# A change to a kernel

A Trainium2 kernel in raw Bass. Each change is traced through the code before it is run; then its result is given, and at the end why.

## The inputs

From the reference program:

~~~python
kernel_name = 'mk_perceiver_d2_seqx_r8_5d47d2'
~~~

The reference program's inputs, by name, type and shape:

~~~text
x: float32 [2, 128, 256]
ctx_2048: float32 [2, 2048, 256]
itok_BxS_0_1023: int32 [2, 128]
L0_xattn_W_kvc: float32 [256, 64]
L0_xattn_W_dq: float32 [256, 96]
L0_xattn_W_uq: float32 [96, 2048]
L0_xattn_W_qr: float32 [96, 1024]
L0_xattn_W_uk: float32 [64, 2048]
L0_xattn_W_kr: float32 [64, 64]
L0_xattn_W_uv: float32 [64, 2048]
L0_xattn_W_o: float32 [2048, 256]
L0_attn_W_in: float32 [1024, 256]
L0_attn_conv_w: float32 [512, 4]
L0_attn_conv_b: float32 [512]
L0_attn_W_x: float32 [160, 512]
L0_attn_W_dt: float32 [512, 128]
L0_attn_b_dt: float32 [512]
L0_attn_A_log: float32 [512, 16]
L0_attn_Dp: float32 [512]
L0_attn_W_out: float32 [256, 512]
L0_ffn_W1: float32 [1024, 256]
L0_ffn_W2: float32 [256, 1024]
L1_xattn_Wq: float32 [256, 256]
L1_xattn_bq: float32 [256]
L1_xattn_Wkv: float32 [256, 512]
L1_xattn_bkv: float32 [512]
L1_xattn_Wp: float32 [256, 256]
L1_xattn_bp: float32 [256]
L1_attn_weight_qkv: float32 [768, 256]
L1_attn_weight_out: float32 [256, 256]
L1_ffn_router_weight: float32 [8, 256]
L1_ffn_sh_gate: float32 [1024, 256]
L1_ffn_sh_up: float32 [1024, 256]
L1_ffn_sh_down: float32 [256, 1024]
L1_ffn_r_gate: float32 [128, 256]
L1_ffn_r_up: float32 [128, 256]
L1_ffn_r_down: float32 [256, 128]
~~~

## The kernel

This version passes the check below. Parts that the changes do not touch are left out, as marked.

~~~python
from contextlib import ExitStack
import concourse.bass as bass
from concourse import mybir
ALU = mybir.AluOpType
ACT = mybir.ActivationFunctionType
AX = mybir.AxisListType
F32 = mybir.dt.float32
BF16 = mybir.dt.bfloat16
F16 = mybir.dt.float16
U8 = mybir.dt.uint8
I32 = mybir.dt.int32
P = 128
B, L, D = 2, 128, 256
T = B * L
CH = D // P
NKEY = 2048
KEYS = B * NKEY
# ... lines 18 to 20 left out
H = 16
HD, KVC, QC, R = 128, 64, 96, 64
LOOKBACK = 8
WIN = LOOKBACK + 1
GQ = P // H
NG = T // GQ
# ... lines 27 to 30 left out
DI, DS, DC, DR = 512, 16, 4, 128
ET = DI // P
S3 = 3 * 2 * DS
LP = L + DC - 1
FF = 1024
FT = FF // P
HW = D // H
PAIRS = H // 2
CK = 512
CT = CK // P
NC = KEYS // CK
# ... lines 42 to 44 left out
E = 8
# ... lines 46 to 50 left out
W2 = CH * FF + FT * D
W3 = 2 * (CH * D + D) + CH * 3 * D + CH * D + 2 * CH * (FF + P) + (FT + 1) * D + CH * E
ARENA = 40400
# ... lines 54 to 64 left out
        self.engine, self.semaphore, self.n, self.off = engine, semaphore, 0, 0
# ... lines 66 to 69 left out
def perceiver_kernel(nc, x_d, seg_d, segrep_d, ctx_d, ctxT_d, rope_d, cst_d, w0a_d, w0q_d, w0b_d, w1_d, w2_d, w3_d, fill_d, out_d):
    with ExitStack() as ctx:
        def sb(name, shape, dt=F32):
            return ctx.enter_context(nc.sbuf_tensor(name, shape, dt))
        def sem(name):
            return ctx.enter_context(nc.semaphore(name))
# ... lines 76 to 79 left out
        ident, back = cst[:, 0:128], cst[:, 128:129]
# ... lines 81 to 87 left out
        xnT = sb("xnT", [P, CH, T])
# ... lines 89 to 93 left out
        spare = sb("spare", [P, 1])
        w1 = sb("w1", [P, W1])
        vrow = sb("vrow", [P, PAIRS, KT * 2 * HW], F16)
        arena = sb("arena", [P, ARENA])
# ... lines 98 to 163 left out
        kvg = take([NG, KVC])
        phase()
        krow = take([B, WIN, 2 * KVC])
# ... lines 167 to 170 left out
        def part(n):
            taken[0] += n
            return w1[:, taken[0] - n:taken[0]]
        w_in = part(CH * 2 * DI).rearrange("p (c n) -> p c n", c=CH)
        w_x = part(ET * (DR + S3)).rearrange("p (c n) -> p c n", c=ET)
        w_dt = part(DI)
        w_out = part(ET * D).rearrange("p (c n) -> p c n", c=ET)
        conv_at = taken[0]
        conv_w = part(ET * DC).rearrange("p (t k) -> p t k", t=ET)
        conv_b, b_dt, dskip = part(ET), part(ET), part(ET)
        a_log = part(ET * DS).rearrange("p (t s) -> p t s", t=ET)
        w_kv = part(CH * 2 * D).rearrange("p (c n) -> p c n", c=CH)
        b_k, b_v = part(D), part(CH)
        assert taken[0] == W1
        phase()
        xpad = take([ET, B, LP])
        zT = take([ET * T])
        acc = take([ET, T])
        th = take([ET * T])
        xc = take([ET * T])
        dtT = take([T])
        bcT = take([T], rows=S3)
        delta = take([ET, T])
        u = take([ET, T])
        aneg = take([ET, DS])
        dA = take([2, ET, T])
        dbx = take([2, ET, T])
        hst = take([2, ET * T])
# ... lines 199 to 204 stand in the diff
        kmx = take([CT * H])
        krs = take([CT * H])
        ksc = take([NC * CT * H])
        tq = take([CT * H, HW])
# ... lines 209 to 217 left out
        vT = take([CH, KEYS])
        vmx = take([CH, NC + 1])
        vsc = sb("vsc", [P, CH])
        vrs = take([CH])
        ksT = take([NC // 2, P])
# ... lines 223 to 229 left out
        assert at[0] <= w2_at
        phase()
        s_sb = [take([KEYS]), arena[:, w2_at:w2_at + KEYS], w1[:, 0:KEYS]]
# ... lines 233 to 244 left out
        w3_at = cx_at
# ... lines 246 to 250 left out
        w3a = at[0] - w3_at
# ... lines 252 to 293 left out
        pe_step = sem("pe_step")
# ... lines 295 to 308 left out
        kc_sb = sem("kc_sb")
        st_kv = sem("st_kv")
        ld_kvg = sem("ld_kvg")
        ld_w1 = sem("ld_w1")
# ... lines 313 to 315 left out
        dbx_ready = sem("dbx_ready")
        hc_made = sem("hc_made")
        ld_b = [sem(f"ld_b{k}") for k in range(4)]
        c_ps = sem("c_ps")
        acc_read = sem("acc_read")
        k_scaled = sem("k_scaled")
        kmx_made = sem("kmx_made")
# ... lines 323 to 328 stand in the diff
        kT_sb = sem("kT_sb")
        ks_ps = sem("ks_ps")
        ksT_sb = sem("ksT_sb")
        st_ks = sem("st_ks")
# ... lines 333 to 340 left out
        dt_sb = sem("dt_sb")
        st_bc = sem("st_bc")
        ld_w3a = sem("ld_w3a")
# ... lines 344 to 358 left out
        delta_ready = sem("delta_ready")
        u_ready = sem("u_ready")
# ... lines 361 to 388 left out
        v_sb = sem("v_sb")
        v_ps = sem("v_ps")
        xz = sem("xz")
        xz_sb = sem("xz_sb")
        conv = sem("conv")
        tanh_made = sem("tanh_made")
        z_gate = sem("z_gate")
        aneg_ready = sem("aneg_ready")
        dlin_abs = sem("dlin_abs")
        sp_ln = sem("sp_ln")
# ... lines 399 to 428 left out
        xc_ready = sem("xc_ready")
# ... lines 430 to 439 left out
        act_chain = sem("act_chain")
        ks_scr = dram("ks_scr", (H, KEYS), F32)
        kv_scr = dram("kv_scr", (T, WIN, KVC), F32)
        bc_scr = dram("bc_scr", (DS, 2, T), F32)
# ... lines 444 to 450 stand in the diff
            sp.dma_start(xres[:, :, :], x_d).then_inc(ld_x, 16)
            sp.dma_start(cst[:, :], cst_d).then_inc(ld_cst, 16)
            sp.dma_start(seg_i[:, :], seg_d).then_inc(ld_seg, 16)
            sp.dma_start(w0a[:, 0:HALF_A], w0a_d[:, 0:HALF_A]).then_inc(ld_w0a[0], 16)
            sp.dma_start(w0q[:, :], w0q_d).then_inc(ld_w0q, 16)
            sp.dma_start(w0a[:, HALF_A:W0A], w0a_d[:, HALF_A:W0A]).then_inc(ld_w0a[1], 16)
            sp.dma_start(segg_i[:, :], segrep_d).then_inc(ld_segg, 16)
            sp.wait_ge(got_rope[1], 16)
            columns_d = ctxT_d.rearrange("p (c k) -> p c k", c=CH)
            for b in range(B):
# ... lines 461 to 476 stand in the diff
                    sp.wait_ge(dbx_ready, n - 3)
                sp.dma_start(bcb[:, n % 4, :], bc_scr[n:n + 1, 0, :].partition_broadcast(P).rearrange("p o t -> p (o t)"))\
                  .then_inc(ld_b[n % 4], 16)
            sp.dma_start(w2[:, :], w2_d).then_inc(ld_w2, 16)
            sp.dma_start(arena[:, w3_at:w3_at + w3a], w3_d[:, 0:w3a]).then_inc(ld_w3a, 16)
            sp.wait_ge(dt_sb, 2)
            sp.dma_start(bc_scr.rearrange("s a t -> a s t"), bcT[0:2 * DS, :]).then_inc(st_bc, 16)
            sp.wait_ge(st_bc, 16)
            for n in range(DS):
                inputs(n)
            sp.wait_ge(th_done, 2)
            sp.dma_start(p8.rearrange("p a n -> p (a n)").bitcast(F32), fill_d.partition_broadcast(P).rearrange("p o n -> p (o n)"))\
              .then_inc(ld_p8, 16)
            sp.wait_ge(ksT_sb, 1)
            for a in range(2 * CT):
                sp.dma_start(ks_scr.rearrange("h (j a p) -> a h j p", a=2 * CT, p=P)[a], ksT[a * H:(a + 1) * H, :, :])\
                  .then_inc(st_ks, 16)
            sp.wait_ge(st_ks, 16 * 2 * CT)
            def head_scales(h):
                sp.dma_start(ksb[h % 2], ks_scr[h:h + 1, :].partition_broadcast(P).rearrange("p o k -> p (o k)"))\
                  .then_inc(ld_ks[h % 2], 16)
            head_scales(0)
            sp.wait_ge(vq_ready, 4)
            sp.dma_start(w3b, w3_d[:, w3a:W3]).then_inc(ld_w3b, 16)
            sp.wait_ge(vr_tr, 8)
            head_scales(1)
            for h in range(2, H):
                sp.wait_ge(s_read, 8 * (h - 2) + 8)
                head_scales(h)
            for b in range(B):
                sp.wait_ge(y_ready, b + 1)
                sp.dma_start(out_d[:, b, :], xres[:, b, :]).then_inc(st_out, 16)
            sp.wait_ge(st_out, 16 * B)
        @block.gpsimd
        def _(pool):
            pool.memset(spare[:, :], 0.0).then_inc(half, 1)
# ... lines 513 to 524 left out
            for b in range(B):
                pool.indirect_dma_start(rrow[:, b, :], None, rope_d, bass.IndirectOffsetOnAxis(ap=idx[:, B + b:B + b + 1], axis=0))\
                    .then_inc(got_rope[b], 16)
# ... lines 528 to 533 stand in the diff
            pool.wait_ge(bk3_part, 1)
            pool.tensor_tensor(rest3[0:S3, :], b_k[0:S3, :], bk3[0:S3, :], ALU.subtract).then_inc(bk3_part, 1)
            pool.wait_ge(bk3_part, 2)
            pool.tensor_copy(bk3[2 * DS:4 * DS, :], rest3[2 * DS:4 * DS, :]).then_inc(bk3_ready, 1)
            pool.tensor_copy(bk3[4 * DS:S3, :], rest3[4 * DS:S3, :]).then_inc(bk3_part, 1)
            pool.wait_ge(bk3_part, 3)
            pool.tensor_tensor(rest3[4 * DS:S3, :], rest3[4 * DS:S3, :], bk3[4 * DS:S3, :], ALU.subtract).then_inc(bk3_part, 1)
# ... lines 541 to 546 stand in the diff
                    .then_inc(ksc_made, 1)
            root(1, 0)
            scales_of(0)
            root(1, 1)
            scales_of(1)
            pool.wait_ge(dt_sb, 2)
            pool.tensor_copy(c3[0:S3, :], bcT[0:S3, :]).then_inc(c3_part, 1)
            pool.wait_ge(c3_part, 1)
            pool.tensor_tensor(rest3[0:S3, :], bcT[0:S3, :], c3[0:S3, :], ALU.subtract).then_inc(c3_part, 1)
            pool.wait_ge(c3_part, 2)
            pool.tensor_copy(c3[2 * DS:4 * DS, :], rest3[2 * DS:4 * DS, :]).then_inc(c3_ready, 1)
            pool.tensor_copy(c3[4 * DS:S3, :], rest3[4 * DS:S3, :]).then_inc(c3_part, 1)
            pool.wait_ge(c3_part, 3)
            pool.tensor_tensor(rest3[4 * DS:S3, :], rest3[4 * DS:S3, :], c3[4 * DS:S3, :], ALU.subtract).then_inc(c3_part, 1)
            pool.wait_ge(c3_part, 4)
            pool.tensor_copy(c3[4 * DS:S3, :], rest3[4 * DS:S3, :]).then_inc(c3_ready, 1)
            pool.wait_ge(c3_ready, 2)
            def input_of(i, s):
                n = 2 * i + s
                pool.wait_ge(ld_b[n % 4], 16 * (n // 4) + 16)
                if i:
                    pool.wait_ge(h_ready, 2 * i)
                pool.tensor_tensor(dbx[:, s], u[:, :, :], bcb[:, n % 4, :].unsqueeze(1).broadcast_to([P, ET, T]), ALU.mult)\
                    .then_inc(dbx_ready, 1)
            def sum_of(i):
                pool.wait_ge(hc_made, 2 * i + 2)
# ... lines 573 to 583 stand in the diff
                    scales_of(i + 2)
                input_of(i + 1, 1)
                sum_of(i)
# ... lines 587 to 591 left out
            def exponent(u):
# ... lines 593 to 597 left out
                pool.tensor_scalar(mx2[:, slot:slot + 1], mx1[:, slot:slot + 1], chunk[3], -1.0, ALU.max, ALU.mult).then_inc(mx_all, 1)
                pool.wait_ge(mx_all, 2 * u + 2)
                pool.tensor_scalar(nb[:, slot:slot + 1], mx2[:, slot:slot + 1], LN255, None, ALU.add).then_inc(nb_ready, 1)
            def query_columns(h):
                pool.tensor_scalar(qz[h // 8][:, h % 8, :], qT2[:, h // 8, :], hmask[:, h % 8:h % 8 + 1], None, ALU.mult)\
                    .then_inc(qz_pool, 1)
            for b in range(B):
                pool.wait_ge(qT_sb, b + 1)
                pool.tensor_scalar(qz[0][:, 0, b * L:(b + 1) * L], qT2[:, 0, b * L:(b + 1) * L], hmask[:, 0:1], None, ALU.mult)\
                    .then_inc(qz_pool, 1)
            query_columns(1)
            for unit in range(UNITS):
                exponent(unit)
                if unit == 2:
                    pool.wait_ge(ld_w3a, 16)
                    for c in range(CH):
                        pool.tensor_scalar(w_p[:, c, :], w_p[:, c, :], vsc[:, c:c + 1], None, ALU.mult).then_inc(wp_scaled, 1)
                    for b in range(B):
                        pool.tensor_tensor(xres[:, b, :], xres[:, b, :], b_p[:, :], ALU.add).then_inc(wp_scaled, 1)
# ... lines 617 to 623 left out
        def _(act):
# ... lines 625 to 631 left out
            act.activation(identb[:, :], ident, ACT.Copy).then_inc(identb_ready, 1)
            act.activation(selb[:, :], selector, ACT.Copy).then_inc(identb_ready, 1)
# ... lines 634 to 636 left out
            act.activation(w_qall[0:QC, :, KVC:2 * KVC], w_qr[0:QC, :, :], ACT.Copy).then_inc(wq_made, 1)
# ... lines 638 to 640 left out
            act.wait_ge(pe_step, QLAT)
            act.activation(q_cT[0:QC, :], bank(7, 0, T, 0, QC), ACT.Copy).then_inc(qlat_sb, 1)
# ... lines 643 to 645 left out
            act.wait_ge(pe_step, WABS)
# ... lines 647 to 658 left out
            def key_rows(b):
                for n in range(3 * b, 3 * b + 3):
                    act.wait_ge(kpr, n + 1)
                    act.activation(krow[:, b, 3 * (n % 3):3 * (n % 3) + 3, 0:KVC],
                                   bank(6 + n % 2, 0, 3 * P).rearrange("p (j k) -> p j k", j=3)[:, :, 0:KVC], ACT.Copy)\
                       .then_inc(kc_sb, 1)
            def key_cat(b):
                for n in range(3 * b, 3 * b + 3):
                    act.wait_ge(kt_tr, n + 1)
                    act.activation(kcat[:, b, 3 * (n % 3):3 * (n % 3) + 3, :],
                                   bank(2 + n % 2, 0, 3 * P).rearrange("p (j k) -> p j k", j=3), ACT.Copy).then_inc(kt_sb, 1)
# ... lines 670 to 680 left out
            def mean(b, c):
                act.wait_ge(ld_cT, 16 * B * CH)
                keys = vT[:, c, b * NKEY:(b + 1) * NKEY]
                act.activation(keys, keys, ACT.Copy, accum_out=mT[:, CH * b + c:CH * b + c + 1]).then_inc(means, 1)
            key_cat(0)
            key_rows(1)
# ... lines 687 to 694 left out
            def prob_columns(n):
                act.wait_ge(pt_tr, n + 1)
                act.activation(pT[0:GK1, 4 * n:4 * n + 4, :], bank(2 + n % 2, 0, 512, 0, GK1)
                               .rearrange("p (g r) -> p g r", g=4), ACT.Copy).then_inc(pt_sb, 1)
            def latent_columns(n):
                act.wait_ge(pv0, n + 1)
                act.activation(oT.rearrange("k p (g i) -> k g p i", i=GQ)[:, 8 * n:8 * n + 8],
                               bank(4 + n % 2, 0, 512).rearrange("k (g p i) -> k g p i", g=8, p=PAIRS), ACT.Copy).then_inc(ot_sb, 1)
            for n in range(2):
                prob_columns(n)
            act.wait_ge(pe_step, MLAT)
            for b in range(B):
                act.activation(kvg[0:1, b * GB:(b + 1) * GB, :], bank(7, b * KVC, KVC, 0, 1).unsqueeze(1)
                               .broadcast_to([1, GB, KVC]), ACT.Copy, scale=1.0 / NKEY).then_inc(kvm_ready, 1)
            for n in range(2, 4):
                prob_columns(n)
# ... lines 711 to 723 stand in the diff
                act.wait_ge(k_scaled, i + 1)
                link(act.activation(tq_f, tq_f, ACT.Identity, bias=cst[:, 274:275]))
                if i:
                    act.wait_ge(kt_ps, i)
                act.activation(kint.rearrange("p t d -> p (t d)"), tq_f, ACT.Identity, bias=cst[:, 315:316]).then_inc(kint_ready, 1)
            def key_columns(i):
                act.wait_ge(kt_ps, i + 1)
                act.activation(kT[:, :, i * CK:(i + 1) * CK], bank(4, 0, 512).bitcast(BF16).rearrange("r (c k) -> r c k", c=CH),
                               ACT.Copy).then_inc(kT_sb, 1)
# ... lines 733 to 760 stand in the diff
            for t in range(ET):
# ... lines 762 to 774 stand in the diff
                for t in range(ET):
                    ins = act.activation(dA[:, s, t, :].rearrange("p (b l) -> p b l", b=B)[:, :, 1:L],
                                         delta[:, t, :].rearrange("p (b l) -> p b l", b=B)[:, :, 1:L], ACT.Exp,
                                         scale=aneg[:, t, 2 * i + s:2 * i + s + 1])
# ... lines 779 to 787 stand in the diff
                decay(i + 1, 1)
                if i + 2 < NC:
# ... lines 790 to 795 stand in the diff
                v = vT[:, n // 2, (n % 2) * KEYS // 2:(n % 2 + 1) * KEYS // 2]
                act.activation(v, v, ACT.Identity, bias=cst[:, 274:275], scale=vrs[:, n // 2:n // 2 + 1]).then_inc(v_round, 1)
            act.wait_ge(vsc_ready, 1)
# ... lines 799 to 804 left out
            for n in range(4):
                act.wait_ge(ff_q, n + 1)
                act.activation(aT[:, 2 * n:2 * n + 2, :], hq[:, 2 * n:2 * n + 2, :], ACT.Gelu_apprx_tanh, scale=0.1)\
                   .then_inc(ff_a, 1)
            columns(3, 0)
            act.activation(spare[:, :], spare[:, :], ACT.Exp)
            def value_rows(n):
                m, q = n // 4, n % 4
                act.wait_ge(vr_tr, n + 1)
                act.activation(vrow.rearrange("k p (t n) -> k t p n", n=2 * HW)[:, 8 * q:8 * q + 8, 4 * m:4 * m + 4, :],
                               bank(6 - n % 2, 0, 512).bitcast(BF16).rearrange("k (t p n) -> k t p n", t=8, p=4), ACT.Copy)\
                   .then_inc(vr_sb, 1)
            def query_columns(b):
                act.wait_ge(pe_step, (Q_TR0, Q_TR1)[b])
                act.activation(qT2[:, :, b * L:(b + 1) * L], bank((4, 7)[b], 0, L).bitcast(BF16).rearrange("r (c q) -> r c q", c=CH),
                               ACT.Copy).then_inc(qT_sb, 1)
# ... lines 821 to 828 left out
            def probabilities(u):
# ... lines 830 to 833 left out
                if u < LAST:
                    act.activation(out8[:, :, 0], s_sb[u % 3], ACT.Exp,
                                   bias=nb[:, u % 3:u % 3 + 1], accum_out=zall[:, u:u + 1]).then_inc(p_ready, 1)
                    return
                for k, z in enumerate((zall[:, u:u + 1], zlast[:, 0:1], zlast[:, 1:2])):
                    keys = (slice(0, NKEY), slice(NKEY, NKEY * 3 // 2), slice(NKEY * 3 // 2, KEYS))[k]
                    act.activation(out8[:, keys, 0], s_sb[u % 3][:, keys], ACT.Exp,
                                   bias=nb[:, u % 3:u % 3 + 1], accum_out=z).then_inc(p_ready, 1)
            def columns16(u, c):
# ... lines 843 to 846 left out
                act.activation(ptr[:, c, :].bitcast(F32), bank(4 + n % 3, 0, 512), ACT.Copy).then_inc(ptr_sb[1], 1)
# ... lines 848 to 855 left out
            for b in range(B):
                act.wait_ge(pe_step, (ON_TR0, ON_TR1)[b])
# ... lines 858 to 861 left out
            act.wait_ge(pe_step, VALUE0_MADE)
            act.activation(orow[:, 0, :], bank(5, 0, D), ACT.Copy).then_inc(oa_first, 1)
            act.wait_ge(pe_step, Q_MADE)
            act.activation(q1[:, :], bank(2, 0, D), ACT.Copy, scale=HW ** -0.5).then_inc(q1_sb, 1)
            def self_columns(b):
                act.wait_ge(pe_step, (OA_TR0, OA_TR1)[b])
# ... lines 868 to 870 left out
            act.activation(e2[:, :, :], s2[:, :, :], ACT.Exp).then_inc(e2_ready, 1)
# ... lines 872 to 876 left out
            act.activation(te[:, :, :], te[:, :, :], ACT.Exp).then_inc(te_ready, 1)
            for k in range(FT + 1):
# ... lines 879 to 881 left out
                act.activation(tg[:, k % 2, :], bank(k % 4, 0, T), ACT.Tanh, scale=0.5).then_inc(moe_t, 1)
        @block.vector
        def _(dve):
            link = Chain(dve, dve_chain)
            def normalise(k, arrive=None, apart=False):
# ... lines 887 to 890 left out
                for b in range(B):
# ... lines 892 to 899 left out
                    dve.tensor_scalar(ln_ve[:, b:b + 1], ln_mv[:, b, 1:2], EPS, None, ALU.add).then_inc(ln_var, 1)
# ... lines 901 to 909 left out
            for b in range(B):
                ins = dve.tensor_scalar(idx[:, b:b + 1], base[:, b:b + 1], float(b * NKEY), None, ALU.add)
            ins.then_inc(idx_ready, 1)
# ... lines 913 to 934 left out
            for n in range(6):
# ... lines 936 to 938 left out
                dve.wait_ge(kc_sb, n + 1)
# ... lines 940 to 946 left out
                ins = dve.tensor_tensor(r[:, 1, :, R // 2:R], raw[:, :, 0:R // 2], angles[:, :, R + R // 2:2 * R], ALU.mult)
                ins.then_inc(kr_ps, 1)
                dve.wait_ge(kr_ps, n + 1)
                dve.tensor_tensor(krow[:, b, 3 * f:3 * f + 3, KVC:2 * KVC], r[:, 0], r[:, 1], ALU.add).then_inc(kr_sb, 1)
            def largest_scores(b):
# ... lines 952 to 954 left out
                dve.tensor_tensor(s, s, m.unsqueeze(2).broadcast_to([P, GB, GK1]), ALU.subtract).then_inc(sc_ready, 1)
            def probabilities_of(b):
                s, m = sc[:, b * GB:(b + 1) * GB, :], mx[:, b * GB:(b + 1) * GB]
                dve.wait_ge(sc_exp, b + 1)
                link(dve.tensor_reduce(m, s, AX.X, ALU.add))
                link(dve.reciprocal(m, m))
                dve.tensor_tensor(s, s, m.unsqueeze(2).broadcast_to([P, GB, GK1]), ALU.mult).then_inc(probs, 1)
            for n in range(8):
                dve.wait_ge(scored, n + 1)
                dve.tensor_tensor(sc[:, 4 * n:4 * n + 4, 1:GK1], bank(n % 2, 0, 4 * GK).rearrange("p (g k) -> p g k", g=4),
                                  mask[:, 4 * n:4 * n + 4, 1:GK1], ALU.add).then_inc(sc_ps, 1)
# ... lines 966 to 973 left out
            def key_maxima(i):
                dve.wait_ge(k_ps, i + 1)
                if i:
                    dve.wait_ge(ksc_made, i)
                dve.tensor_reduce(kmx[:, :], raw_keys(i), AX.X, ALU.max, apply_absolute_value=True).then_inc(kmx_made, 1)
            def scaled_keys(i):
                dve.wait_ge(ksc_made, i + 1)
                link(dve.reciprocal(krs[:, :], ksc[:, i * CT * H:(i + 1) * CT * H]))
                if i:
# ... lines 983 to 989 stand in the diff
                ins = dve.tensor_tensor(xres[:, b, :], bank(b, 0, D), xres[:, b, :], ALU.add)
                if b == B - 1:
                    ins.then_inc(mla_done, 1)
                    dve.wait_ge(mla_done, 1)
# ... lines 994 to 1046 stand in the diff
                dve.wait_ge(dA_ready, 2 * i + s + 1)
                dve.wait_ge(dbx_ready, 2 * i + s + 1)
                dve.tensor_tensor_scan(hst[:, s, :], dA[:, s].rearrange("p t n -> p (t n)"),
                                       dbx[:, s].rearrange("p t n -> p (t n)"), 0.0, ALU.mult, ALU.add).then_inc(h_ready, 1)
            def read_out(i, s):
# ... lines 1052 to 1055 left out
                dve.tensor_tensor(hc[:, s], hst[:, s, :].rearrange("p (t n) -> p t n", t=ET),
                                  bank(5, s * T, T).unsqueeze(1).broadcast_to([P, ET, T]), ALU.mult).then_inc(hc_made, 1)
            for i in range(NC):
                scan(i, 0)
                scan(i, 1)
                read_out(i, 0)
                if i + 2 < NC:
                    key_maxima(i + 2)
# ... lines 1064 to 1075 stand in the diff
                                               in1=zT[:, n * 512:(n + 1) * 512], op0=ALU.mult, op1=ALU.mult).then_inc(gated, 1)
            def integer_values(n):
                half = slice((n % 2) * KEYS // 2, (n % 2 + 1) * KEYS // 2)
                dve.wait_ge(v_round, n + 1)
                dve.tensor_scalar(vqb[:, n // 2, half], vT[:, n // 2, half], MAGIC, QMAX, ALU.subtract, ALU.min).then_inc(vq_ready, 1)
            integer_values(0)
            def mixed(b):
                dve.wait_ge(added_out, MIX_OUT + b + 1)
                dve.tensor_tensor(xres[:, b, :], bank(2 + b, 0, D), xres[:, b, :], ALU.add).then_inc(res_added, 1)
# ... lines 1085 to 1088 left out
            for n in range(4):
                h2 = hq[:, 2 * n:2 * n + 2, :].rearrange("p m t -> p (m t)")
                dve.wait_ge(ff_h, n + 1)
                link(dve.tensor_scalar(h2, bank(n, 0, 512), 10.0, 32767.0, ALU.mult, ALU.min))
                link(dve.tensor_scalar(h2, h2, -32768.0, MAGIC, ALU.max, ALU.add))
# ... lines 1094 to 1099 left out
            def fed(b):
                dve.wait_ge(added_out, FF_OUT + b + 1)
                dve.tensor_tensor(xres[:, b, :], bank(4 + b, 0, D), xres[:, b, :], ALU.add).then_inc(res_added, 1)
                dve.wait_ge(res_added, B + b + 1)
            normalise(3, fed, apart=True)
            def integer_queries(b):
                dve.wait_ge(pe_step, (Q_PS0, Q_PS1)[b])
# ... lines 1107 to 1119 left out
            def maxima(u, c):
# ... lines 1121 to 1127 left out
                keys = slice(c * 1024, (c + 1) * 1024)
# ... lines 1129 to 1131 left out
            def columns16(u, c):
# ... lines 1133 to 1136 left out
                dve.tensor_scalar(ptr[:, c, :], bank(4 + n % 3, 0, 512).bitcast(F16), -1024.0, None, ALU.add).then_inc(ptr_sb[0], 1)
# ... lines 1138 to 1156 left out
            for b in range(B):
                ins = dve.tensor_tensor(onrm[:, b, :].rearrange("q (h d) -> q h d", d=HW),
                                        bank(7, 0, 512).rearrange("q (h b d) -> q b h d", h=H, b=B)[:, b],
                                        rz.rearrange("q (h b) -> q b h", b=B)[:, b].unsqueeze(2).broadcast_to([P, H, HW]), ALU.mult).then_inc(on_rows, 1)
# ... lines 1161 to 1166 left out
            dve.wait_ge(pe_step, KEYS_MADE)
# ... lines 1168 to 1172 left out
            dve.tensor_tensor(s2[:, :, :], s2[:, :, :], m2.unsqueeze(1).broadcast_to([P, 2, H]), ALU.subtract).then_inc(e2_arg, 1)
# ... lines 1174 to 1177 left out
            dve.wait_ge(pe_step, VALUES_MADE)
            dve.wait_ge(oa_first, 1)
            for m in range(2):
                ins = dve.tensor_tensor(pv2[:, m, :].rearrange("p (h d) -> p h d", d=HW),
# ... lines 1182 to 1185 left out
            dve.tensor_tensor(orow[:, 1, :], pv2[:, 0, :], pv2[:, 1, :], ALU.add).then_inc(oa_rows, 1)
# ... lines 1187 to 1190 left out
            dve.wait_ge(pe_step, LOGITS)
            for b in range(B):
                ins = dve.max(top[:, b, :], bank(7, b * E, E))
            link(ins)
            dve.tensor_tensor(te[:, :, :], top[:, :, 0:2], top[:, :, 0:1].broadcast_to([P, B, 2]), ALU.subtract).then_inc(te_arg, 1)
# ... lines 1196 to 1207 left out
            for b in range(B):
                ins = dve.scalar_tensor_tensor(out=xres[:, b, :], in0=bank(6, b * D, D), scalar=comb[:, b:b + 1], in1=xres[:, b, :],
# ... lines 1210 to 1215 left out
        def _(pe):
# ... lines 1217 to 1269 left out
            def project_keys(b):
                pe.wait_ge(gt_sb, 5 * b + 5)
                for n in range(3 * b, 3 * b + 3):
                    if n >= 2:
                        pe.wait_ge(kc_sb, n - 1)
# ... lines 1275 to 1280 left out
            def turned_keys(b):
                for n in range(3 * b, 3 * b + 3):
                    pe.wait_ge(kc_sb, n + 1)
# ... lines 1284 to 1350 left out
            for b in range(B):
                for c in range(CH):
                    mm = pe.matmul(bank(7, b * KVC, KVC, 0, 1), mT[:, CH * b + c:CH * b + c + 1], w_kcat[:, c, 0:KVC],
                                   start=(c == 0), stop=(c == CH - 1))
            mm.then_inc(pe_step, 1)
            prob_columns(2)
            prob_columns(3)
            def keys(i):
                if i > 1:
                    pe.wait_ge(k_scaled, i)
                k_at = 2 if i else 6
                for a in range(2):
                    pe.matmul(bank(k_at + a, 0, 2 * D), selb[0:S3, 0:1].broadcast_to([S3, P]),
                              bk3[0:S3, :].unsqueeze(1).broadcast_to([S3, 2, D]),
                              start=True, stop=False, skip_group_check=True)
                    for t in range(2):
                        for c in range(CH):
                            k = (2 * a + t) * P
                            mm = pe.matmul(bank(k_at + a, t * D, D), vT[:, c, i * CK + k:i * CK + k + P], w_kv[:, c, 0:D],
# ... lines 1370 to 1379 stand in the diff
                pe.wait_ge(kint_ready, i + 1)
                if i:
                    pe.wait_ge(kT_sb, i)
                for c in range(CH):
# ... lines 1384 to 1387 left out
            pe.wait_ge(ld_kvg, 16 * WIN)
# ... lines 1389 to 1394 left out
            pe.wait_ge(ld_w1, 16)
            keys(0)
            for n in range(4, 8):
                prob_columns(n)
            weighted_latents(2)
            weighted_latents(3)
# ... lines 1401 to 1423 stand in the diff
            for t in range(ET):
                mm = pe.matmul(bank(5 + t // 2, (t % 2) * T, T), w_dt[:, t * P:(t + 1) * P], dtT[:, :], start=True, stop=True)
            mm.then_inc(pe_step, 1)
            pe.wait_ge(kT_sb, 1)
            for c in range(ET):
# ... lines 1429 to 1436 stand in the diff
            for n in range(2):
                mm = pe.matmul(bank(6 + n, 0, 512), ident, hc[:, 0].rearrange("p t n -> p (t n)")[:, n * 512:(n + 1) * 512],
                               start=True, stop=True)
            mm.then_inc(skip_read, 1)
            pe.wait_ge(dt_sb, 2)
            def read_rows(i):
                if i:
                    pe.wait_ge(hc_made, 2 * i)
                for s in range(2):
                    n = DS + 2 * i + s
                    mm = pe.matmul(bank(5, s * T, T), selb[0:S3, n:n + 1].broadcast_to([S3, P]), c3[0:S3, :],
                                   start=True, stop=True)
                mm.then_inc(c_ps, 1)
            def sum_of(i, s, rows):
                pe.wait_ge(hc_made, 2 * i + s + 1)
                for n in range(2):
                    mm = pe.matmul(bank(6 + n, 0, 512), ident, rows[:, n * 512:(n + 1) * 512],
                                   start=False, stop=True, skip_group_check=True)
                return mm
            def first_sum(i):
                sum_of(i, 0, hc[:, 0].rearrange("p t n -> p (t n)")).then_inc(hc_used[0], 1)
# ... lines 1458 to 1465 stand in the diff
                    values_of(i + 2, 1)
                first_sum(i)
                read_rows(i + 1)
            pe.wait_ge(kT_sb, NC)
            for j in range(NC // 2):
                mm = pe.transpose(bank(4, j * P, P), ksc[:, j * P:(j + 1) * P], ident)
            mm.then_inc(ks_ps, 1)
            pe.wait_ge(hc_used[1], NC)
            sum_of(NC - 2, 1, th)
            first_sum(NC - 1)
            pe.wait_ge(hc_made, 2 * NC)
            for n in range(2):
                pe.matmul(bank(6 + n, 0, 512), ident, hc[:, 1].rearrange("p t n -> p (t n)")[:, n * 512:(n + 1) * 512],
                          start=False, stop=True, skip_group_check=True).then_inc(th_done, 1)
            pe.wait_ge(k_scaled, NC)
            for b in range(B):
                for t in range(ET):
                    if b == 0:
                        pe.wait_ge(gated, t // 2 + 1)
                    mm = pe.matmul(bank(2 + b, 0, D), acc[:, t, b * L:(b + 1) * L], w_out[:, t, :],
                                   start=(t == 0), stop=(t == ET - 1))
# ... lines 1487 to 1493 left out
            pe.wait_ge(v_sb, 2 * NC)
# ... lines 1495 to 1509 left out
            pe.wait_ge(ld_w3a, 16)
            for b in range(B):
                pe.matmul(bank(2 + b, 0, D), ones[0:1, 0:P], b_q[0:1, :], start=True, stop=False, skip_group_check=True)
            def queries(b):
# ... lines 1514 to 1517 left out
                mm.then_inc(pe_step, 1)
# ... lines 1519 to 1530 left out
            def query_columns(b):
# ... lines 1532 to 1535 left out
                mm.then_inc(pe_step, 1)
# ... lines 1537 to 1712 left out
def kernel(**inputs):
# ... lines 1714 to 1746 left out
    w1 = np.concatenate([
# ... lines 1748 to 1779 left out
~~~

## The check

Each version is built for the chip and then run in the instruction-level simulator with its race detector on. The run must end, and the outputs must be finite and agree with the reference within bounds. A version can fail by a data race, a semaphore race, a deadlock, NaN or inf, wrong values, a read of memory that it has not written, or a refusal by the build. The simulator fills memory that was never written with NaN and refuses most reads of bytes that still belong to an earlier tile. The race detector takes semaphore waits and drains, with what follows from them, as order. Queue order serves between TensorE's matmuls and transposes, except in the row-tile case below; on another engine it does not order a compute instruction's write after an earlier compute instruction's read, whatever the distance. It also counts as data races, when nothing orders them, two engines on one PSUM bank and 32-partition quadrant, reads included; two matmuls from different row tiles of one tiling mode into one bank and quadrant; and two Pool instructions in which different Q7 cores both read or both write the same 16 partitions, the cores being counted from each operand's start partition. A wait on an engine's compute instruction covers its earlier compute instructions. Most reads of SBUF or PSUM bytes last written under another tensor's name are refused, padding included.

## Change 1, to the kernel above

~~~diff
--- before.py
+++ after.py
@@ -199,6 +199,9 @@
         hc = take([2, ET, T])
         bcb = take([4, T])
         w2_at = at[0]
+        zth = arena[:, 0:ET * T]
+        taps_at = w2_at + W2
+        diag = arena[:, taps_at:taps_at + ET * DC * P].rearrange("p (t k n) -> p t k n", t=ET, k=DC)
         w2 = take([W2])
         cx_at = at[0]
         at[0] += 2 * CT * D
@@ -323,6 +326,7 @@
         ksc_made = sem("ksc_made")
         skip_read = sem("skip_read")
         conv_half = sem("conv_half")
+        diag_made = sem("diag_made")
         routed_out = sem("routed_out")
         kint_ready = sem("kint_ready")
         kt_ps = sem("kt_ps")
@@ -444,7 +448,7 @@
         def bank(k, at_, n, row=0, rows=P):
             return ps[row:row + rows, k, at_:at_ + n]
         def turned_bank(k, b):
-            return 7 if b == 0 else 1 if k == 3 else 6
+            return 7 if b == 0 else {1: 0, 3: 1}.get(k, 6)
         block = ctx.enter_context(nc.Block())
         @block.sync
         def _(sp):
@@ -461,16 +465,7 @@
                 for c in range(CH):
                     sp.dma_start(vT[:, c, b * NKEY:(b + 1) * NKEY], columns_d[:, c, b * NKEY:(b + 1) * NKEY]).then_inc(ld_cT, 16)
             sp.dma_start(w0b[:, :], w0b_d).then_inc(ld_w0b, 16)
-            def key_rows(b):
-                sp.wait_ge(kc_sb, 3 * b + 3)
-                sp.dma_start(kv_scr[b * L:(b + 1) * L, :, :], krow[:, b, :, 0:KVC]).then_inc(st_kv, 16)
-            key_rows(0)
-            key_rows(1)
             sp.dma_start(w1[:, :], w1_d).then_inc(ld_w1, 16)
-            sp.wait_ge(st_kv, 32)
-            for j in range(WIN):
-                sp.dma_start(kvg[1 + j * GQ:1 + (j + 1) * GQ, :, :], kv_scr[:, j, :].rearrange("(g i) k -> i g k", i=GQ))\
-                  .then_inc(ld_kvg, 16)
             sp.wait_ge(mla_done, 1)
             def inputs(n):
                 if n >= 4:
@@ -528,6 +523,15 @@
             for b in range(B):
                 pool.wait_ge(got_rows[b], 16)
                 pool.wait_ge(got_rope[b], 16)
+            def key_rows(b):
+                pool.wait_ge(kc_sb, 3 * b + 3)
+                pool.dma_start(kv_scr[b * L:(b + 1) * L, :, :], krow[:, b, :, 0:KVC]).then_inc(st_kv, 16)
+            key_rows(0)
+            key_rows(1)
+            pool.wait_ge(st_kv, 32)
+            for j in range(WIN):
+                pool.dma_start(kvg[1 + j * GQ:1 + (j + 1) * GQ, :, :], kv_scr[:, j, :].rearrange("(g i) k -> i g k", i=GQ))\
+                    .then_inc(ld_kvg, 16)
             pool.wait_ge(ld_w1, 16)
             pool.wait_ge(scored, 8)
             pool.tensor_copy(bk3[0:S3, :], b_k[0:S3, :]).then_inc(bk3_part, 1)
@@ -541,6 +545,10 @@
             pool.wait_ge(bk3_part, 4)
             pool.tensor_copy(bk3[4 * DS:S3, :], rest3[4 * DS:S3, :]).then_inc(bk3_ready, 1)
             pool.wait_ge(bk3_ready, 2)
+            pool.wait_ge(conv_half, 1)
+            for t in range(ET):
+                for n in range(DC):
+                    pool.tensor_scalar(diag[:, t, n, :], ident, conv_w[:, t, n:n + 1], None, ALU.mult).then_inc(diag_made, 1)
             def scales_of(i):
                 pool.wait_ge(kmx_made, i + 1)
                 pool.tensor_scalar(ksc[:, i * CT * H:(i + 1) * CT * H], kmx[:, :], 1.0 / QMAX, 1e-8, ALU.mult, ALU.max)\
@@ -573,11 +581,9 @@
                 pool.wait_ge(hc_used[1], i + 1)
                 pool.tensor_tensor(th[:, :], th[:, :],
                                    hc[:, 1].rearrange("p t n -> p (t n)"), ALU.add).then_inc(hc_used[1], 1)
-            pool.wait_ge(delta_ready, 1)
+            pool.wait_ge(delta_ready, 2)
             pool.memset(th[:, :], 0.0).then_inc(hc_used[1], 1)
             pool.wait_ge(u_ready, 1)
-            input_of(0, 0)
-            input_of(0, 1)
             for i in range(NC - 1):
                 input_of(i + 1, 0)
                 if i + 2 < NC:
@@ -711,13 +717,16 @@
             exponentials(1)
             latent_columns(0)
             latent_columns(1)
+            act.wait_ge(ld_w1, 16)
+            link(act.activation(aneg[:, :, :], a_log, ACT.Exp))
+            act.activation(aneg[:, :, :], aneg[:, :, :], ACT.Copy, scale=-1.0).then_inc(aneg_ready, 1)
             for n in range(4, 8):
                 prob_columns(n)
             latent_columns(2)
             latent_columns(3)
             def values_of(i, m):
                 act.wait_ge(v_ps, 2 * i + 2)
-                act.activation(vT[:, m, i * CK:(i + 1) * CK], bank(m if i else 2 + m, 0, CK), ACT.Identity, bias=b_v[:, m:m + 1])\
+                act.activation(vT[:, m, i * CK:(i + 1) * CK], bank(m, 0, CK), ACT.Identity, bias=b_v[:, m:m + 1])\
                    .then_inc(v_sb, 1)
             tq_f = tq.rearrange("p a b -> p (a b)")
             def integers(i):
@@ -733,28 +742,20 @@
             integers(0)
             columns(1, 0)
             columns(1, 1)
-            for m in range(CH):
-                values_of(0, m)
             key_columns(0)
-            act.wait_ge(ld_w1, 16)
             act.wait_ge(conv_half, 1)
-            for m in range(4):
+            for m in range(2):
                 act.wait_ge(xz, m + 1)
-                if m < 2:
-                    act.activation(xpad[:, 2 * m:2 * m + 2, :, DC - 1:LP], bank(m, 0, 512)
-                                   .rearrange("p (t b l) -> p t b l", t=2, b=B), ACT.Copy).then_inc(xz_sb, 1)
-                    for t in range(2 * m, 2 * m + 2):
-                        ins = act.activation(acc[:, t, :], bank(m, (t % 2) * T, T), ACT.Identity, bias=conv_b[:, t:t + 1],
-                                             scale=conv_w[:, t, DC - 1:DC])
-                    ins.then_inc(xz_sb, 1)
-                else:
-                    act.activation(zT[:, (m - 2) * 512:(m - 1) * 512], bank(m, 0, 512), ACT.Copy).then_inc(xz_sb, 1)
-            act.wait_ge(conv, 2)
-            act.activation(th[:, :], acc.rearrange("p t n -> p (t n)"), ACT.Tanh).then_inc(tanh_made, 1)
-            act.wait_ge(xz_sb, 6)
-            act.activation(hst[:, 0, :], zT[:, :], ACT.Tanh, scale=0.5).then_inc(tanh_made, 1)
-            link(act.activation(aneg[:, :, :], a_log, ACT.Exp))
-            act.activation(aneg[:, :, :], aneg[:, :, :], ACT.Copy, scale=-1.0).then_inc(aneg_ready, 1)
+                act.activation(xpad[:, 2 * m:2 * m + 2, :, DC - 1:LP], bank(m, 0, 512)
+                               .rearrange("p (t b l) -> p t b l", t=2, b=B), ACT.Copy).then_inc(xz_sb, 1)
+            acc_f = acc.rearrange("p t n -> p (t n)")
+            for m in range(2):
+                act.wait_ge(conv, m + 1)
+                for t in range(2 * m, 2 * m + 2):
+                    ins = act.activation(acc[:, t, :], bank(5 + m, (t % 2) * T, T), ACT.Identity, bias=conv_b[:, t:t + 1])
+                link(ins)
+                act.activation(th[:, m * 512:(m + 1) * 512], acc_f[:, m * 512:(m + 1) * 512], ACT.Tanh).then_inc(tanh_made, 1)
+            integers(1)
             act.wait_ge(pe_step, DLAT)
             act.activation(dtT[:, :], bank(7, 0, T), ACT.Copy).then_inc(dt_sb, 1)
             act.wait_ge(pe_step, DLIN)
@@ -762,13 +763,13 @@
                 ins = act.activation(th[:, t * T:(t + 1) * T], bank(5 + t // 2, (t % 2) * T, T), ACT.Abs, bias=b_dt[:, t:t + 1])
                 if t % 2:
                     ins.then_inc(dlin_abs, 1)
-            act.wait_ge(pe_step, DBC)
-            act.activation(bcT[0:S3, :], bank(4, T, T, 0, S3), ACT.Copy).then_inc(dt_sb, 1)
             act.wait_ge(dlin_abs, 2)
             link(act.activation(th[:, :], th[:, :], ACT.Exp, scale=-1.0))
-            act.activation(th[:, :], th[:, :], ACT.Ln, bias=1.0).then_inc(sp_ln, 1)
+            for m in range(2):
+                act.activation(th[:, m * 512:(m + 1) * 512], th[:, m * 512:(m + 1) * 512], ACT.Ln, bias=1.0).then_inc(sp_ln, 1)
+            act.activation(spare[:, :], spare[:, :], ACT.Exp)
             act.wait_ge(aneg_ready, 1)
-            act.wait_ge(delta_ready, 1)
+            act.wait_ge(delta_ready, 2)
             def decay(i, s):
                 if i:
                     act.wait_ge(h_ready, 2 * i + s - 1)
@@ -779,9 +780,9 @@
                 ins.then_inc(dA_ready, 1)
             decay(0, 0)
             decay(0, 1)
-            for m in range(CH):
-                values_of(1, m)
-            integers(1)
+            for i in range(2):
+                for m in range(CH):
+                    values_of(i, m)
             for i in range(NC - 1):
                 decay(i + 1, 0)
                 key_columns(i + 1)
@@ -790,6 +791,11 @@
                     for m in range(CH):
                         values_of(i + 2, m)
                     integers(i + 2)
+            for m in range(2):
+                act.wait_ge(xz, 3 + m)
+                act.activation(zT[:, m * 512:(m + 1) * 512], bank(m, 0, 512), ACT.Copy).then_inc(xz_sb, 1)
+            act.wait_ge(xz_sb, 4)
+            act.activation(zth[:, :], zT[:, :], ACT.Tanh, scale=0.5).then_inc(tanh_made, 1)
             act.wait_ge(ks_ps, 1)
             act.activation(ksT.rearrange("r j k -> r (j k)"), bank(4, 0, 512), ACT.Copy).then_inc(ksT_sb, 1)
             def rounded(n):
@@ -983,7 +989,14 @@
                     dve.wait_ge(kint_ready, i)
                 dve.tensor_tensor(tq[:, :, :], raw_keys(i), krs.unsqueeze(2).broadcast_to([P, CT * H, HW]), ALU.mult).then_inc(k_scaled, 1)
             def attended(b):
-                if b:
+                if not b:
+                    dve.wait_ge(ld_w1, 16)
+                    taps = w1[:, conv_at:conv_at + ET * DC + ET]
+                    dve.tensor_scalar(taps, taps, 0.5, None, ALU.mult).then_inc(conv_half, 1)
+                    dve.wait_ge(st_kv, 32)
+                    dve.memset(xpad[:, :, :, 0:DC - 1], 0.0)
+                else:
+                    link(dve.memset(dA[:, :, :, :], 0.0))
                     key_maxima(0)
                     scaled_keys(0)
                 dve.wait_ge(mla_out, b + 1)
@@ -994,53 +1007,42 @@
                 else:
                     link(ins)
             normalise(1, attended, apart=True)
-            dve.wait_ge(ld_w1, 16)
-            taps = w1[:, conv_at:conv_at + ET * DC + ET]
-            dve.tensor_scalar(taps, taps, 0.5, None, ALU.mult).then_inc(conv_half, 1)
-            dve.wait_ge(conv_half, 1)
-            link(dve.memset(xpad[:, :, :, 0:DC - 1], 0.0))
-            dve.memset(dA[:, :, :, :], 0.0)
+            key_maxima(1)
+            scaled_keys(1)
             def largest(i):
                 dve.wait_ge(v_sb, 2 * i + 2)
                 dve.tensor_reduce(vmx[:, :, i:i + 1], vT[:, :, i * CK:(i + 1) * CK], AX.X, ALU.max,
                                   apply_absolute_value=True).then_inc(vmx_made, 1)
-            largest(0)
+            acc_f = acc.rearrange("p t n -> p (t n)")
             for m in range(2):
-                dve.wait_ge(xz_sb, 2 * m + 2)
-                for k in range(DC - 1):
-                    for t in range(2 * m, 2 * m + 2):
-                        a = acc[:, t, :].rearrange("p (b l) -> p b l", b=B)
-                        ins = dve.scalar_tensor_tensor(out=a, in0=xpad[:, t, :, k:k + L], scalar=conv_w[:, t, k:k + 1], in1=a,
-                                                       op0=ALU.mult, op1=ALU.add)
-                    if k < DC - 2:
-                        link(ins)
-                ins.then_inc(conv, 1)
-            acc_f = acc.rearrange("p t n -> p (t n)")
-            dve.wait_ge(tanh_made, 1)
-            dve.scalar_tensor_tensor(out=xc[:, :], in0=th[:, :], scalar=1.0, in1=acc_f, op0=ALU.add, op1=ALU.mult).then_inc(xc_ready, 1)
-            dve.wait_ge(xc_ready, 1)
+                dve.wait_ge(tanh_made, m + 1)
+                dve.scalar_tensor_tensor(out=xc[:, m * 512:(m + 1) * 512], in0=th[:, m * 512:(m + 1) * 512], scalar=1.0,
+                                         in1=acc_f[:, m * 512:(m + 1) * 512], op0=ALU.add, op1=ALU.mult).then_inc(xc_ready, 1)
+            dve.wait_ge(xc_ready, 2)
             for t in range(ET):
                 ins = dve.tensor_scalar(hc[:, 0, t, :], xc[:, t * T:(t + 1) * T], dskip[:, t:t + 1], None, ALU.mult)
             ins.then_inc(skip, 1)
-            dve.wait_ge(tanh_made, 2)
-            dve.scalar_tensor_tensor(out=zT[:, :], in0=hst[:, 0, :], scalar=1.0, in1=zT[:, :], op0=ALU.add, op1=ALU.mult)\
-               .then_inc(z_gate, 1)
-            key_maxima(1)
-            scaled_keys(1)
             for t in range(ET):
                 if t % 2 == 0:
                     dve.wait_ge(dlin_abs, t // 2 + 1)
                 ins = dve.tensor_scalar(acc[:, t, :], bank(5 + t // 2, (t % 2) * T, T), b_dt[:, t:t + 1], None, ALU.add)
             ins.then_inc(acc_read, 1)
+            dve.wait_ge(pe_step, DBC)
+            dve.tensor_copy(bcT[0:S3, :], bank(4, T, T, 0, S3)).then_inc(dt_sb, 1)
             dve.wait_ge(acc_read, 1)
-            dve.wait_ge(sp_ln, 1)
             delta_f, u_f = delta.rearrange("p t n -> p (t n)"), u.rearrange("p t n -> p (t n)")
-            dve.scalar_tensor_tensor(out=delta_f, in0=acc_f, scalar=0.0, in1=th[:, :], op0=ALU.max, op1=ALU.add)\
-               .then_inc(delta_ready, 1)
-            dve.wait_ge(delta_ready, 1)
+            for m in range(2):
+                dve.wait_ge(sp_ln, m + 1)
+                dve.scalar_tensor_tensor(out=delta_f[:, m * 512:(m + 1) * 512], in0=acc_f[:, m * 512:(m + 1) * 512], scalar=0.0,
+                                         in1=th[:, m * 512:(m + 1) * 512], op0=ALU.max, op1=ALU.add).then_inc(delta_ready, 1)
+            dve.wait_ge(delta_ready, 2)
             dve.tensor_tensor(u_f, delta_f, xc[:, :], ALU.mult).then_inc(u_ready, 1)
             dve.wait_ge(skip_read, 1)
-            dve.wait_ge(z_gate, 1)
+            dve.wait_ge(u_ready, 1)
+            for s in range(2):
+                dve.wait_ge(ld_b[s], 16)
+                dve.tensor_tensor(dbx[:, s], u[:, :, :], bcb[:, s, :].unsqueeze(1).broadcast_to([P, ET, T]), ALU.mult)\
+                   .then_inc(dbx_ready, 1)
             def scan(i, s):
                 if i:
                     dve.wait_ge(hc_made, 2 * i - 1 + s)
@@ -1064,12 +1066,19 @@
                 read_out(i, 1)
                 if i + 2 < NC:
                     scaled_keys(i + 2)
-                if i + 1 < NC:
+                if i + 2 < NC:
                     largest(i + 1)
+                if i == NC - 2:
+                    largest(0)
+                    largest(NC - 1)
+                    dve.wait_ge(tanh_made, 3)
+                    dve.scalar_tensor_tensor(out=zT[:, :], in0=zth[:, :], scalar=1.0, in1=zT[:, :], op0=ALU.add, op1=ALU.mult)\
+                       .then_inc(z_gate, 1)
             dve.wait_ge(vmx_made, NC)
             link(dve.tensor_reduce(vmx[:, :, NC:NC + 1], vmx[:, :, 0:NC], AX.X, ALU.max))
             link(dve.tensor_scalar(vsc[:, :], vmx[:, :, NC], 1.0 / QMAX, 1e-8, ALU.mult, ALU.max))
             dve.reciprocal(vrs[:, :], vsc[:, :]).then_inc(vsc_ready, 1)
+            dve.wait_ge(z_gate, 1)
             for n in range(2):
                 dve.wait_ge(th_done, n + 1)
                 dve.scalar_tensor_tensor(out=acc_f[:, n * 512:(n + 1) * 512], in0=bank(6 + n, 0, 512), scalar=0.5,
@@ -1370,10 +1379,10 @@
                                            start=False, stop=(c == CH - 1), skip_group_check=True)
                 mm.then_inc(k_ps, 1)
             def values_of(i, m):
-                if i > 1:
+                if i:
                     pe.wait_ge(v_sb, 2 * i + m - 1)
                 for c in range(CH):
-                    mm = pe.matmul(bank(m if i else 2 + m, 0, CK), w_kv[:, c, D + m * P:D + (m + 1) * P], vT[:, c, i * CK:(i + 1) * CK],
+                    mm = pe.matmul(bank(m, 0, CK), w_kv[:, c, D + m * P:D + (m + 1) * P], vT[:, c, i * CK:(i + 1) * CK],
                                    start=(c == 0), stop=(c == CH - 1))
                 mm.then_inc(v_ps, 1)
             def key_columns(i):
@@ -1401,23 +1410,29 @@
             attended(1)
             pe.wait_ge(k_scaled, 1)
             columns(1, 0)
-            values_of(0, 0)
-            values_of(0, 1)
+            keys(1)
             columns(1, 1)
             key_columns(0)
             pe.wait_ge(ln_cols, 2 * B)
-            for m in range(2 * ET):
-                if m == ET:
-                    pe.wait_ge(v_sb, CH)
-                for c in range(CH):
-                    mm = pe.matmul(bank(m // 2, (m % 2) * T, T), w_in[:, c, m * P:(m + 1) * P], xnT[:, c, :],
-                                   start=(c == 0), stop=(c == CH - 1))
-                if m % 2:
-                    mm.then_inc(xz, 1)
-            pe.wait_ge(xz_sb, 6)
-            keys(1)
-            pe.wait_ge(xc_ready, 1)
+            def into_inner(m):
+                for t in range(2):
+                    for c in range(CH):
+                        mm = pe.matmul(bank(m % 2, t * T, T), w_in[:, c, (2 * m + t) * P:(2 * m + t + 1) * P], xnT[:, c, :],
+                                       start=(c == 0), stop=(c == CH - 1))
+                mm.then_inc(xz, 1)
+            into_inner(0)
+            into_inner(1)
+            pe.wait_ge(diag_made, ET * DC)
+            for m in range(2):
+                pe.wait_ge(xz_sb, m + 1)
+                for t in range(2 * m, 2 * m + 2):
+                    for n in range(DC):
+                        mm = pe.matmul(bank(5 + m, (t % 2) * T, T), diag[:, t, n, :], xpad[:, t, :, n:n + L],
+                                       start=(n == 0), stop=(n == DC - 1))
+                mm.then_inc(conv, 1)
+            values_of(0, 0)
             for c in range(ET):
+                pe.wait_ge(xc_ready, c // 2 + 1)
                 mm = pe.matmul(bank(7, 0, T), w_x[:, c, 0:DR], xc[:, c * T:(c + 1) * T], start=(c == 0), stop=(c == ET - 1))
             mm.then_inc(pe_step, 1)
             pe.wait_ge(dt_sb, 1)
@@ -1429,8 +1444,7 @@
                 mm = pe.matmul(bank(4, T, T, 0, S3), w_x[:, c, DR:DR + S3], xc[:, c * T:(c + 1) * T],
                                start=(c == 0), stop=(c == ET - 1))
             mm.then_inc(pe_step, 1)
-            values_of(1, 0)
-            values_of(1, 1)
+            values_of(0, 1)
             pe.wait_ge(skip, 1)
             pe.wait_ge(dlin_abs, 2)
             pe.wait_ge(acc_read, 1)
@@ -1458,8 +1472,14 @@
             pe.wait_ge(acc_read, 1)
             pe.wait_ge(c3_ready, 2)
             read_rows(0)
+            values_of(1, 0)
+            values_of(1, 1)
             for i in range(NC - 1):
                 key_columns(i + 1)
+                if i == NC - 2:
+                    pe.wait_ge(v_sb, CH * NC)
+                    into_inner(2)
+                    into_inner(3)
                 if i + 2 < NC:
                     keys(i + 2)
                     values_of(i + 2, 0)
~~~

### Trace

1. Hunks in order.
- Layout: `zth` on arena columns 0..1023; `taps_at = w2_at + W2`; `diag` on 2048 columns from there.
- `diag_made` added. `turned_bank(1, 1)` goes from 6 to 0.
- The `kv_scr` store and the `kvg` loads move from SP to Pool, so the `w1` load loses its `kc_sb` waits.
- Pool builds 16 diagonal tiles after `conv_half`; Pool waits `delta_ready` 2; `input_of(0, ...)` leaves Pool.
- ACT: `aneg` early; `values_of` always in bank m; convolution taken from banks 5 and 6; `Ln` in halves; `zT` and `zth` late; the `bcT` copy moves away.
- DVE: `conv_half`, the pad memset and the `dA` memset move into `attended`; it makes the first two `dbx`, copies `bcT`, and does the late gate.
- PE: `into_inner`, convolution by matmul, new places for `keys(1)` and `values_of`.

2. Moved key rows. Pool waits `kc_sb` 3 and 6, stores, waits `st_kv` 32 (two stores of 16), then issues nine loads, each adding 16 to `ld_kvg`. PE's `pe.wait_ge(ld_kvg, 16 * WIN)` still asks for 144. The `kc_sb` producers on ACT need nothing from this part of Pool, so no cycle shows. `w1` is a tensor of its own, so its earlier load needs no room in the arena.

3. Does the pad memset hit `krow` while it is read? `krow` and `xpad` belong to successive phases. DVE has waited `st_kv` 32, and `scored` 8 is a PE increment issued after the turned keys. That covers the DMA and the transposes.

4. Do the early writes of `aneg` and `dA` strike tiles of the preceding phase? From the start of the phase: xpad 1048, four buffers of 1024 make 5144, dtT and bcT 5656, delta and u 7704, aneg to 7768, dA to 9816. What the earlier phase holds at 7704..9816 is in left-out lines, so nothing is charged here.

5. `diag` addresses. `w2_at = at[0]`, then `w2 = take([W2])`, then `cx_at = at[0]`. With `take` advancing by W2 columns, `taps_at = w2_at + W2` equals `cx_at`. `diag` is ET*DC*P = 4*4*128 = 2048 columns, exactly the gap of `at[0] += 2 * CT * D` = 2*4*256 = 2048. So it does not run into `kmx`.

6. Who else uses that gap? `w3_at = cx_at` is printed, and so is `w3a = at[0] - w3_at`. The load is `sp.dma_start(arena[:, w3_at:w3_at + w3a], w3_d[:, 0:w3a])`. It writes from the first column of `diag`. The exact `w3a` is in left-out lines, but any positive length covers `diag[:, 0, 0, 0]`.

7. When is that load issued? SP runs `sp.wait_ge(mla_done, 1)`, defines `inputs`, issues the `w2` load and then the `w3a` load. The first wait after them is `sp.wait_ge(dt_sb, 2)`. No hunk adds a wait on `conv`, `xc_ready` or `diag_made` in front of it. `mla_done` is incremented by DVE at the end of `attended(1)`, after `mla_out` 2.

8. When is `diag` read? PE issues the convolution after `pe.wait_ge(ln_cols, 2 * B)`, the two `into_inner` calls and `pe.wait_ge(diag_made, ET * DC)`, which is 16. `ln_cols` 4 requires the normalised rows of both batches, hence work after `mla_done`. The convolution's 16 matmuls with `diag[:, t, n, :]` therefore lie after the event that releases the SP load, and nothing makes the load wait for them. First trip: t = 0, n = 0 reads columns 0..127 of `diag`; the load writes those same columns. PE does not wait on `ld_w3a` before that read either (its wait comes much later, after the output projection). The read and the DMA write are unordered both ways.

9. Is Pool's write ordered with the load? Pool writes `diag` after `conv_half` 1, incremented by DVE in `attended(0)`. The possible order to SP would be Pool, `ksc_made`, DVE `scaled_keys(0)` (called in `attended(1)`), then `mla_done`. `scaled_keys(0)` does wait `ksc_made` 1, and Pool issues that after `diag`. So the Pool write may well be ordered before the load, since a wait on a compute instruction covers its engine's earlier compute instructions. That makes matters worse rather than better: the load then lands on finished `diag` bytes, before or during the PE reads. The conflict of step 8 remains on every schedule.

10. Could the load be ordered through another engine? The Trainium skill's DMA page says ordering comes from the completion semaphore, and that semaphore waits happen on the issuing sequencer. SP's printed waits before the load end at `mla_done`; the left-out SP part precedes it. There is no closing line.

11. PSUM, briefly. `columns(1, 1)` in bank 0 follows DVE's read of bank 0 in `attended(0)`, and `into_inner(0)` waits `ln_cols` 4. Convolution in banks 5 and 6: bank 6 held `keys(0)`, and PE has waited `k_scaled` 1. `w_dt` into banks 5 and 6 waits `dt_sb` 1, which ACT issues after reading the convolution. `values_of(0, m)` follows `xz_sb` 1 and 2. DVE's `bcT` read of bank 4 waits `DBC`, and PE waits `dt_sb` 2 before later `key_columns`. These close.

12. `zth` and the gate. `zth` lies over `xpad` (1048 columns if the phase starts at 0), and ACT has long waited `conv` 2. `tanh_made` reaches 3 and DVE waits 3, then `z_gate` before the final product. These agree.

13. Shared counters. `dbx_ready`: DVE makes 1 and 2, while Pool's first one waits `h_ready` 2, which DVE gives after those. `dt_sb`: ACT makes 1 and DVE makes 2, the second after `DBC`, itself after PE's wait on 1. `delta_ready` reaches 2 wherever 2 is asked. No ambiguity shows.

14. Hang check. `largest(1)` at i = 0 needs `v_sb` 4: `values_of(0)` and `values_of(1)`, which ACT issues after its first two decays and PE after `read_rows(0)`. `read_rows(0)` needs `c3_ready`, which Pool makes after `dt_sb` 2. No cycle appears. At i = NC - 2 = 6, `into_inner(2)` waits `v_sb` 16, and ACT has made all sixteen by then.

15. Weighing. The certain fault is steps 6 to 8: the `w3a` DMA overwrites `diag` with no order against the convolution matmuls. Wrong values could follow from it too, but the race is met first. The left-out early-phase layout is only a possible second place. The forecast is a data race between the SP load into `arena` at `w3_at` and PE's reads of `diag`.

Verdict before the run: it fails with a data race (chance of passing: 7 in 100).

### Result

The version failed with a data race.

~~~text
RaceCondition: Single-core race (core 0)
READ(arena) without proper synchronization with prior op WRITE(arena) that updates ld_w3a to 16, but this READ only waited on ld_w3a >= 0. The prior op is SDMA packets on HWDGE queue of SP (qSPDynamicHW) engines 0,1,2,3,4,5,6,7,8,9,10,11,12,13,14,15 (#14 on engine 0).
Prior Instruction I-68 :  SP DMACopy out=[dt.float32@arena_set+21080:[[40400, 128], [1, 1536]]] in=[dt.float32@in_w3_set:[[10512, 128], [1, 1536]]] queue=qSPDynamicHW mode=Copy oob_is_err=True cce_op=AluOpType.bypass single_packet=False ant_dge_precooked=True  update:S[ld_w3a]+=16
Current Instruction I-2863 :  PE Matmult wait:S[xz_sb]>=1 out=[dt.float32@ps_set+2560:[[4096, 128], [1, 256]]] in=[dt.float32@arena_set:[[40400, 128], [131, 2], [1, 128]], dt.float32@arena_set+21080:[[40400, 128], [1, 128]]] start_tensor_calc=True stop_tensor_calc=False tile_size=(128, 128) tile_position=(0, 0) 
~~~

## Trying a fix

Steps 6 to 8 of the trace found this fault. I-68 is SP's load, 1536 columns from arena+21080, `ld_w3a` to 16; I-2863 is the first convolution matmul, reading 128 columns of `diag` at +21080 after `xz_sb` 1. The load must follow both counts of `conv`.

~~~diff
--- before.py
+++ after.py
@@ -474,4 +474,5 @@
                   .then_inc(ld_b[n % 4], 16)
             sp.dma_start(w2[:, :], w2_d).then_inc(ld_w2, 16)
+            sp.wait_ge(conv, 2)
             sp.dma_start(arena[:, w3_at:w3_at + w3a], w3_d[:, 0:w3a]).then_inc(ld_w3a, 16)
             sp.wait_ge(dt_sb, 2)
~~~

The second `conv` increment stands on the last matmul that reads `diag`, and Pool's writes precede it through `diag_made` 16, so the load now follows both. The convolution needs nothing that SP issues later, and SP's next wait, `dt_sb` 2, lies after it anyway, so no cycle arises. No count changes. The remaining risk is a second race in the late gate, the early `values_of` or a left-out arena tile. Chance of passing: 80 in 100.

The patched version passed the check.

The run confirms that holding SP for `conv` 2 clears the race and that no other fault shows; the patched version was not run on a chip. It is a cure: every `diag` read now precedes the load. What it gives up is the load's overlap with the convolution. By the printed lines, issuing the `w3a` load below SP's `dt_sb` 2 wait would order it too, since DVE's increment there waits for `DBC`, which PE raises after the convolution. The other hunks passed only together, and none was tested alone.

## Why change 1 failed

The deciding rule is in the Trainium skill's DMA page: the DMA engines wait on no semaphore, so a load is held back behind another engine's reads only by a wait on the sequencer that issues it, here SP. Before the change the load stood at the same place, behind `mla_done`, but `diag` did not exist, and the printed lines put no tenant on those columns. A chip could be harmed, since weights can replace taps before they are read (not run).

The trace in hindsight. Steps 5 to 8 decided it, and the length in the message settles the `w3a` that step 6 left open: the load covers the first 12 of the 16 `diag` tiles. Two side remarks are false, and neither bears on the race. Step 10 speaks of a left-out SP part, but SP's whole stream is printed. Step 14 puts PE's `values_of(0)` after `read_rows(0)`, but PE issues `values_of(0, 0)` after the convolution and `values_of(0, 1)` after the `bcT` matmuls, both before `read_rows(0)`; only `values_of(1)` comes after it. Step 9's "before or during the PE reads" is too narrow: with no order the load may also land after them, as step 8's "unordered both ways" allows.

Step 3 rested on left-out lines for where `scored` is raised and where `krow` lies. Step 4 left the earlier phase's tiles open, and the patched version's pass shows no conflict there; step 8's `ln_cols` increments are also unprinted. Step 12's condition, "if the phase starts at 0", is settled: the message puts the `xpad` read at offset 0.

To carry over. When a change puts a new buffer into a gap of a hand-laid arena, list every other write to those columns, by DMA or by an engine. Check that each comes after the new buffer's last reader, or that it and the readers of what it wrote come before the new buffer's first write. For a DMA that must come after a last reader on another engine, the queue that issues it has to wait, directly or through a chain of waits, for that last reader.
